# A change to a kernel

A Trainium2 kernel in Tile. Each change is traced through the code before it is run; then its result is given, and at the end why.

## The inputs

From the reference program:

~~~python
kernel_name = 'mk_gnn_resnorm_d1_gnn_r8_1e477b'
_drawn_inputs = setup_inputs
def setup_inputs(seed: int=0):
    np.random.seed(seed)
    _w = jnp.asarray
    def _rec_inputs():
        import jax
        import jax.numpy as jnp
        _gk = jax.random.key(seed)
        x = -8.776e-05 + 1 * jax.random.normal(jax.random.fold_in(_gk, 1), (1250, 512), jnp.float32)
        _s = jax.random.randint(jax.random.fold_in(_gk, 2), (10000,), 0, 1250, jnp.int32)
        _d = jax.random.randint(jax.random.fold_in(_gk, 3), (10000,), 0, 1250, jnp.int32)
        _loop = jnp.arange(1250, dtype=jnp.int32)
        src = jnp.concatenate([_s, _d, _loop])
        dst = jnp.concatenate([_d, _s, _loop])
        _o = jnp.argsort(dst, stable=True)
        src = src[_o]
        dst = dst[_o]
        return (x, src, dst)
    x, src, dst = _rec_inputs()
    def _L0_gnn_setup():
        import jax, jax.numpy as jnp
        import numpy as np
        N_NODES = 1250
        IN_F = 512
        OUT_F = 512
        N_EDGES = 20000
        GRID_SIZE = 5
        SPLINE_ORDER = 3
        ALPHA = 0.2
        def _grid():
            step = 2.0 / GRID_SIZE
            return jnp.arange(-SPLINE_ORDER, GRID_SIZE + SPLINE_ORDER + 1, dtype=jnp.float32) * step - 1.0
        def _b_splines(x, grid):
            x = x[..., None]
            bases = ((x >= grid[:-1]) & (x < grid[1:])).astype(x.dtype)
            for p in range(1, SPLINE_ORDER + 1):
                left = (x - grid[:-(p + 1)]) / (grid[p:-1] - grid[:-(p + 1)]) * bases[..., :-1]
                right = (grid[p + 1:] - x) / (grid[p + 1:] - grid[1:-p]) * bases[..., 1:]
                bases = left + right
            return bases
        key = jax.random.key(seed)
        k1, k2, k3, k4, k5, k6 = jax.random.split(key, 6)
        h = jax.random.normal(k1, (N_NODES, IN_F), dtype=jnp.float32)
        edge_index = jax.random.randint(k2, (2, N_EDGES), 0, N_NODES, dtype=jnp.int64)
        xav = float(np.sqrt(2.0 / (IN_F + OUT_F))) * 1.414
        W = jax.random.normal(k3, (IN_F, OUT_F), dtype=jnp.float32) * xav
        a = jax.random.normal(k4, (2 * OUT_F, 1), dtype=jnp.float32) * float(np.sqrt(2.0 / (2 * OUT_F + 1)))
        base_w = jax.random.normal(k5, (OUT_F, IN_F), dtype=jnp.float32) * xav
        n_coef = GRID_SIZE + SPLINE_ORDER
        spline_w = jax.random.normal(k6, (OUT_F, IN_F, n_coef), dtype=jnp.float32) * 0.1
        return {'h': h, 'W': W, 'a': a, 'base_w': base_w, 'spline_w': spline_w, 'edge_index': edge_index}
    _L0_gnn_all = _L0_gnn_setup()
    _L0_gnn_in = {k: v for k, v in _L0_gnn_all.items() if k in ('W', 'a', 'base_w', 'spline_w')}
    del _L0_gnn_all
    return {'x': x, 'src': src, 'dst': dst, 'L0_gnn_W': _L0_gnn_in['W'], 'L0_gnn_a': _L0_gnn_in['a'], 'L0_gnn_base_w': _L0_gnn_in['base_w'], 'L0_gnn_spline_w': _L0_gnn_in['spline_w']}
def setup_inputs(seed=0):
    import zlib
    import numpy as np
    out = dict(_drawn_inputs(seed))
    spreads = {}
    factors = {}
    for name, (base, spread) in spreads.items():
        noise = np.random.default_rng([zlib.crc32(name.encode()), seed]).standard_normal(out[name].shape)
        drawn = base * np.exp(spread * noise) if base else spread * noise
        out[name] = jnp.asarray(drawn.astype(out[name].dtype))
    for name, factor in factors.items():
        out[name] = (out[name] * factor).astype(out[name].dtype)
    return out
~~~

## The kernel

This version passes the check below. Parts that the changes do not touch are left out, as marked.

~~~python
import math
from contextlib import ExitStack
import concourse.bass as bass
import concourse.tile as tile
from concourse import mybir
from concourse.bass import ds
from concourse._compat import with_exitstack
FT = mybir.dt.float32
FR = mybir.dt.float32r
BF = mybir.dt.bfloat16
I32 = mybir.dt.int32
I16 = mybir.dt.int16
AF = mybir.ActivationFunctionType
OP = mybir.AluOpType
AX = mybir.AxisListType
PSUM = bass.MemoryType.PSUM
N = 1250
F = 512
E = 21250
NT = (E + 127) // 128
RC = (N + 127) // 128
FC = F // 128
WIN = 48
CB = 256
NB = (N + CB - 1) // CB
PAD_DST = 1 << 14
GROUPS = [[0, 1], [2, 3, 4, 5, 6, 7, 8, 9]]
PH1_DMA = True
BATCH = 12
def rows(q):
    return min(128, N - q * 128)
def win_base(t):
    c = (2 * t + 1) * 64 * N // E
    return max(0, min(N - WIN, c - WIN // 2))
@with_exitstack
def gat_kan(ctx: ExitStack, tc: tile.TileContext, x, xt, src, dst, wbase, wt, avec, wk, out):
# ... lines 37 to 42 left out
    with tc.If(rv < E):
        with tc.tile_pool(name="gen", bufs=1, space=bass.MemoryType.DRAM) as dp:
# ... lines 45 to 47 left out
def general_counts(tc, src, dst, cgen):
    nc = tc.nc
    with tc.tile_pool(name="gc", bufs=1) as cp, tc.tile_pool(name="gw", bufs=2) as wp, \
            tc.tile_pool(name="gp", bufs=1, space=PSUM) as pp:
        io = cp.tile([128, RC * 128], I32)
        nc.gpsimd.iota(io, pattern=[[1, RC * 128]], base=0, channel_multiplier=0)
# ... lines 54 to 58 left out
        for q0 in range(0, RC, 2):
            ps = [[pp.tile([128, 512], FT, name=f"gps{h}{b}") for b in range(3)] for h in range(2)]
# ... lines 61 to 64 left out
            with tc.For_i(0, NT, 1) as t:
                ii = wp.tile([128, 2], I32)
                nc.sync.dma_start(ii[:, 0:1], src[:, ds(t, 1)])
                nc.sync.dma_start(ii[:, 1:2], dst[:, ds(t, 1)])
                fi = wp.tile([128, 2], FT)
                nc.vector.tensor_copy(fi, ii)
                ohr = wp.tile([128, 256], BF)
                nc.vector.tensor_scalar(ohr, iof[:, q0 * 128:q0 * 128 + 256], fi[:, 0:1], None, op0=OP.is_equal)
                ohc = wp.tile([128, N], BF)
                nc.vector.tensor_scalar(ohc, iof[:, :N], fi[:, 1:2], None, op0=OP.is_equal)
                for h in range(2):
                    for b, (c0, w) in enumerate(spans):
                        nc.tensor.matmul(ps[h][b][:, :w], ohr[:, h * 128:(h + 1) * 128], ohc[:, c0:c0 + w],
                                         start=False, stop=False, skip_group_check=True)
            for h in range(2):
                cs = wp.tile([128, N], FT, name="gcs")
# ... lines 81 to 86 stand in the diff
        self.x, self.xt, self.src, self.dst, self.wbase = x, xt, src, dst, wbase
        self.wt, self.avec, self.wk, self.out, self.cgen, self.flag = wt, avec, wk, out, cgen, flag
        self.sfx = "" if cgen is None else "_g"
        self.fast = cgen is None
    def pool(self, ctx, name, **kw):
        return ctx.enter_context(self.tc.tile_pool(name=name + self.sfx, reuse_waits="tile", **kw))
    def bank(self, i, name):
        return self.pp.tile([128, 512], FT, name=name, tag=f"b{i}")
    def run(self):
        with ExitStack() as ctx:
            self.ctx = ctx
            self.pp = self.pool(ctx, "psum", bufs=1, space=PSUM)
            self.cp = self.pool(ctx, "const", bufs=1)
            self.consts()
            with ExitStack() as c1:
                self.c1 = c1
                self.p1 = self.pool(c1, "ph1", bufs=1)
# ... lines 104 to 110 stand in the diff
                self.phase2()
    def consts(self):
        nc, cp = self.nc, self.cp
        self.tsh = cp.tile([128, N], FT, name="tsh")
        self.sp = cp.tile([128, RC], FT, name="sp")
        self.ident = cp.tile([128, 128], FT, name="ident")
        self.acc = cp.tile([128, 16], FT, name="acc")
        nc.gpsimd.memset(self.acc, 0.0)
        self.bias = cp.tile([128, 8], FT, name="bias")
        for i, v in enumerate([1.5, 0.5, -0.5, -1.5, -2.0, 2.0, 2.0 * math.sqrt(3.0), 1e-5]):
# ... lines 121 to 127 stand in the diff
    def load_head(self, hp, tp):
        nc = self.nc
        if self.fast:
            self.di = hp.tile([128, NT], I32, name="di")
            self.si = hp.tile([128, NT], I32, name="si")
            self.wb = hp.tile([128, NT], I32, name="wb")
            nc.sync.dma_start(self.di, self.dst)
            nc.scalar.dma_start(self.si, self.src)
            nc.sync.dma_start(self.wb, bass.AP(tensor=self.wbase.tensor, offset=self.wbase.offset,
                                               ap=[[0, 128], [1, NT]]))
        self.av = tp.tile([128, FC, 2], FT, name="av")
        nc.sync.dma_start(self.av, self.avec)
# ... lines 140 to 147 stand in the diff
            self.io = hp.tile([128, 64, 2], BF, name="io")
            nc.gpsimd.iota(self.io, pattern=[[2, 64], [1, 2]], base=0, channel_multiplier=0,
                           allow_small_or_imprecise_dtypes=True)
# ... lines 151 to 176 stand in the diff
        dup = [128, NT, 2]
        self.cw = hp.tile(dup, BF, name="cw")
        nc.vector.tensor_tensor(self.cw, di[:, :, None].to_broadcast(dup), wb[:, :, None].to_broadcast(dup),
                                OP.subtract)
        ri = hp.tile([128, NT], I32, name="ri")
        qi = hp.tile([128, NT], I32, name="qi")
        nc.vector.tensor_single_scalar(ri, si, 127, op=OP.bitwise_and)
        nc.vector.tensor_single_scalar(qi, si, 7, op=OP.logical_shift_right)
        self.rd = hp.tile(dup, BF, name="rd")
        nc.vector.tensor_copy(self.rd, ri[:, :, None].to_broadcast(dup))
        gf = hp.tile([128, NT], FT, name="gf")
        nc.vector.tensor_scalar(gf, qi, 5.0, None, op0=OP.is_ge)
        ex = hp.tile([128, NT], FT, name="ex")
        nc.vector.tensor_scalar(ex, qi, 4.0, 127.0, op0=OP.mult, op1=OP.add)
        nc.vector.scalar_tensor_tensor(ri, gf, -20.0, ex, op0=OP.mult, op1=OP.add)
        nc.vector.tensor_single_scalar(qi, ri, 23, op=OP.logical_shift_left)
        wq = qi.bitcast(FT)
        self.wg = hp.tile([128, NT, 2, 2], BF, name="wg")
        nc.vector.tensor_tensor(self.wg[:, :, 1, :], wq[:, :, None].to_broadcast(dup),
                                gf[:, :, None].to_broadcast(dup), OP.mult)
        nc.vector.tensor_tensor(self.wg[:, :, 0, :], wq[:, :, None].to_broadcast(dup), self.wg[:, :, 1, :],
# ... lines 198 to 203 stand in the diff
                             skip_group_check=True)
    def onehots(self, op, t0, nb):
# ... lines 206 to 221 stand in the diff
            while c < c0 + WIN:
                b = c // CB
                w = min(c0 + WIN, (b + 1) * CB) - c
                o = self.pc[b][:, :2 * CB].rearrange("p (g c) -> p g c", g=2)
# ... lines 226 to 231 stand in the diff
        nc = self.nc
        ws = self.bank(0, "ws")
        for k in range(FC):
            for o in range(FC):
                nc.tensor.matmul(ws[:, 2 * k:2 * k + 2], self.wts[:, o, k * 128:(k + 1) * 128], self.av[:, o],
                                 start=(o == 0), stop=(o == FC - 1))
        self.wa = tp.tile([128, FC, 2], FT, name="wa")
        nc.scalar.copy(self.wa.rearrange("p k j -> p (k j)"), ws[:, :2 * FC])
    def logits_st(self, tp):
        nc = self.nc
        st = self.bank(1, "st")
        for q in range(RC):
            R = rows(q)
            for k in range(FC):
# ... lines 246 to 249 left out
        R = rows(RC - 1)
        nc.scalar.copy(sv[:, :2 * RC - 2], st[:, :2 * RC - 2])
        nc.scalar.copy(sv[:R, 2 * RC - 2:], st[:R, 2 * RC - 2:2 * RC])
    def logits_t(self, tp):
        nc = self.nc
        mn = tp.tile([128, 5], FT, name="mn")
        tb = []
        for b, (q0, q1) in enumerate([(0, 4), (4, 8), (8, 10)]):
            t = self.bank([0, 2, 1][b], f"tb{b}")
            w = 0
            for q in range(q0, q1):
                R = rows(q)
# ... lines 262 to 266 left out
    def logits_shift(self, mn, tb):
# ... lines 268 to 276 left out
        R = rows(RC - 1)
        nc.vector.tensor_scalar(self.sp[:, :RC - 1], self.sv[:, :RC - 1, 0], mn[:, 3:4], None, op0=OP.add)
        nc.vector.tensor_scalar(self.sp[:R, RC - 1:], self.sv[:R, RC - 1, 0:1], mn[:R, 3:4], None, op0=OP.add)
    def counts(self, q):
        nc = self.nc
        R = rows(q)
        if not self.fast:
            C = self.CC[:, q % 2, :N].bitcast(FT)
            nc.sync.dma_start(C[:R], self.cgen[q, :R, :])
            return C
        g, d = divmod(q, 5)
        C = self.CC[:, q % 2]
        full = NB - 1
        nc.vector.tensor_scalar(C[:R, :full * CB].rearrange("p (b c) -> p b c", c=CB), self.pk[:R, :full, g, :],
                                4 * d, 15, op0=OP.logical_shift_right, op1=OP.bitwise_and)
        w = N - full * CB
# ... lines 293 to 332 stand in the diff
        if w < 256:
            self.nc.gpsimd.memset(self.ath[:, :, w:].bitcast(FT), 0.0)
            self.nc.gpsimd.memset(self.atl[:, :, w:].bitcast(FT), 0.0)
# ... lines 336 to 355 stand in the diff
        nc.scalar.copy(self.agg[g][:, fc, o:o + w], ps[:, :w])
    def weights(self, ip, by_dma):
        nc = self.nc
        wh = self.wp.tile([128, 2, F], FR, name="wh")
        wl = self.wp.tile([128, 2, F], FR, name="wl")
        if by_dma:
            nc.gpsimd.dma_start(wh, self.wk[ip])
            nc.scalar.activation(wl, wh.bitcast(FT), AF.Copy, scale=-1.0)
            nc.gpsimd.dma_start(wl, self.wk[ip], accum_op=OP.add)
        else:
            wf = self.wp.tile([128, 2, F], FT, name="wf")
            nc.sync.dma_start(wf, self.wk[ip])
            nc.scalar.copy(wh, wf)
            nc.vector.tensor_tensor(wl, wf, wh, OP.subtract)
        return wh, wl
    def f_temps(self, g, it):
        nc = self.nc
        fc, c, o, n, cap = it
        if c == 4:
            fs = []
            for j in range(2):
                s = self.cl.tile([128, cap], FT, name="a" if j else "a2")[:, :n]
                nc.scalar.activation(s, self.agg[g][:, fc + j, o:o + n], AF.Silu)
                fs.append((s, -6.0))
            return fs
        u = self.agg[g][:, fc, o:o + n]
        a = self.cl.tile([128, cap], FT, name="a")[:, :n]
        a2 = self.cl.tile([128, cap], FT, name="a2")[:, :n]
        v2 = self.cl.tile([128, cap], FT, name="v2")[:, :n]
        b = self.bias
        nc.scalar.activation(a, u, AF.Abs, scale=2.5, bias=b[:, c:c + 1])
        nc.scalar.activation(a, a, AF.Abs, bias=b[:, 4:5])
        nc.scalar.activation(a, a, AF.Relu, scale=-1.0, bias=b[:, 5:6])
# ... lines 389 to 421 stand in the diff
        r = slice((q - piece[0]) * 128, (q - piece[0]) * 128 + R)
        (fh, fl), (wh, wl) = f[j], w
        p = ps[:R, :]
        nc.tensor.matmul(p, fh[:, r], wh[:, j], start=first, stop=False)
        nc.tensor.matmul(p, fh[:, r], wl[:, j], start=False, stop=False)
        nc.tensor.matmul(p, fl[:, r], wh[:, j], start=False, stop=last)
    def residual(self, q, ps, y, st, xf):
        nc = self.nc
        R = rows(q)
        nc.vector.scalar_tensor_tensor(y[:R], ps[:R, :], -1.0 / 6.0, xf[:R], op0=OP.mult, op1=OP.add,
                                       accum_out=st[:R, 0:1])
    def norm(self, q, y, st, jk):
        nc = self.nc
        R = rows(q)
        nc.vector.tensor_single_scalar(st[:R, 1:2], st[:R, 0:1], -1.0 / F, op=OP.mult)
        nc.scalar.activation(jk[:R], y[:R], AF.Square, bias=st[:R, 1:2], accum_out=st[:R, 2:3])
        nc.scalar.activation(st[:R, 3:4], st[:R, 2:3], AF.Sqrt, bias=self.bias[:R, 7:8], scale=1.0 / F)
        nc.vector.reciprocal(st[:R, 3:4], st[:R, 3:4])
        nc.vector.tensor_tensor(st[:R, 2:3], st[:R, 1:2], st[:R, 3:4], OP.mult)
        nc.scalar.activation(y[:R], y[:R], AF.Identity, bias=st[:R, 2:3], scale=st[:R, 3:4])
        nc.sync.dma_start(self.out[q * 128:q * 128 + R, :], y[:R])
    def phase1(self):
        nc = self.nc
        G0 = GROUPS[0]
        ce = ExitStack()
# ... lines 447 to 457 stand in the diff
                TA = sum(1 for t in range(NT) if win_base(t) < 256)
# ... lines 459 to 477 stand in the diff
                    for g in range(2):
# ... lines 479 to 623 stand in the diff
        qs = GROUPS[1]
        pieces = [qs[:4], qs[4:]]
# ... lines 626 to 691 stand in the diff
        nc.vector.tensor_scalar(C[:, :4 * CB].rearrange("p (b c) -> p b c", c=CB), self.pk[:, :4, 0, :],
                                4 * q, 15, op0=OP.logical_shift_right, op1=OP.bitwise_and)
        nc.vector.tensor_scalar(C[:, 4 * CB:], self.pk[:, 4, 0, :N - 4 * CB],
                                4 * q, 15, op0=OP.logical_shift_right, op1=OP.bitwise_and)
        jk = self.ck.tile([128, N], BF, name="jk")
        nc.scalar.activation(jk, C, AF.Identity, accum_out=acc[:, q:q + 1])
        nq = self.ck.tile([128, N], BF, name="nq")
        nc.vector.scalar_tensor_tensor(nq, C, 1.0, self.sym[:, q, :N], op0=OP.mult, op1=OP.not_equal,
                                       accum_out=acc[:, 10 + q:11 + q])
    def total(self):
        nc, acc = self.nc, self.acc
        tot = self.cp.tile([128, 2], FT, name="tot")
        nc.vector.tensor_reduce(tot[:, 0:1], acc[:, 0:RC], AX.X, OP.add)
# ... lines 705 to 713 left out
def layout(x, src, dst, L0_gnn_W, L0_gnn_a, L0_gnn_base_w, L0_gnn_spline_w):
# ... lines 715 to 719 left out
    W = np.asarray(L0_gnn_W)
# ... lines 721 to 724 left out
    for fc in range(FC):
# ... lines 726 to 733 left out
def kernel(**inputs):
# ... lines 735 to 741 left out
    for name, a in layout(**inputs).items():
        a = _np.ascontiguousarray(a)
        arrays[f"in_{name}_dram"] = a
        args.append(nc.dram_tensor(f"in_{name}_dram", a.shape, _mybir.dt.from_np(a.dtype), kind="ExternalInput").ap())
    for i, (shape, dtype) in enumerate(_OUTS):
        dt = _mybir.dt.from_np(_np.dtype(dtype))
        args.append(nc.dram_tensor(f"out_{i}_dram", shape, dt, kind="ExternalOutput").ap())
# ... lines 749 to 752 left out
~~~

## The check

Each version is built for the chip and then run in the instruction-level simulator with its race detector on. The run must end, and the outputs must be finite and agree with the reference within bounds. A version can fail by a data race, a semaphore race, a deadlock, NaN or inf, wrong values, a read of memory that it has not written, or a refusal by the build. The simulator fills memory that was never written with NaN and refuses most reads of bytes that still belong to an earlier tile. Tile gives a tile its slot at its first write; tiles of one tag take their slots in the order in which the code first writes them, while other ready work may be reordered; a deadlock over slots is found when the kernel is built.

## Change 1, to the kernel above

~~~diff
--- before.py
+++ after.py
@@ -81,6 +81,9 @@
                 for b, (c0, w) in enumerate(spans):
                     nc.vector.tensor_copy(cs[:, c0:c0 + w], ps[h][b][:, :w])
                 nc.sync.dma_start(cgen[q0 + h], cs)
+def drain(g):
+    for _ in g:
+        pass
 class Kernel:
     def __init__(self, tc, x, xt, src, dst, wbase, wt, avec, wk, out, cgen, flag):
         self.tc, self.nc = tc, tc.nc
@@ -104,7 +107,7 @@
                 self.phase1()
             with ExitStack() as c2:
                 self.cl = self.pool(c2, "cls2", bufs=3)
-                self.fp = self.pool(c2, "feat2", bufs=2)
+                self.fp = self.pool(c2, "feat2", bufs=5)
                 self.wp = self.pool(c2, "wts2", bufs=3)
                 self.lp = self.pool(c2, "ln", bufs=3)
                 self.ck = self.pool(c2, "chk", bufs=1)
@@ -121,7 +124,7 @@
             nc.gpsimd.memset(self.bias[:, i:i + 1], v)
         if self.fast:
             self.pk = cp.tile([128, NB, 2, CB], I32, name="pk")
-            self.sym = cp.tile([128, 2, RC * 128], BF, name="sym")
+            self.sym = cp.tile([128, 2, RC * 128], mybir.dt.uint8, name="sym")
         self.agg = [cp.tile([128, FC, 256], FT, name="agg0"), None]
         self.y0 = [cp.tile([128, F], FT, name=f"y0{i}") for i in GROUPS[0]]
         self.s0 = [cp.tile([128, 4], FT, name=f"s0{i}") for i in GROUPS[0]]
@@ -140,8 +143,9 @@
         self.wts = tp.tile([128, FC, F], FT, name="wts")
         nc.sync.dma_start(self.wts, self.wt.rearrange("(k p) i -> p k i", p=128))
         self.xts = tp.tile([128, FC, N], FT, name="xts")
-        for k in range(FC):
-            nc.sync.dma_start(self.xts[:, k], self.xt[k * 128:(k + 1) * 128, :])
+        xr = self.xt.rearrange("(k p) n -> p k n", p=128)
+        for c0, c1 in ((0, 640), (640, N)):
+            nc.sync.dma_start(self.xts[:, :, c0:c1], xr[:, :, c0:c1])
         jp = tp.tile([128, 128], I32, name="jp")
         nc.gpsimd.iota(jp, pattern=[[1, 128]], base=0, channel_multiplier=-1)
         if self.fast:
@@ -151,26 +155,27 @@
             self.zt = hp.tile([128, 512], BF, name="zt")
             nc.gpsimd.memset(self.zt, 0.0)
         nc.vector.tensor_scalar(self.ident, jp, 0.0, None, op0=OP.is_equal)
-    def load_h(self, p1):
-        nc = self.nc
-        self.hh = p1.tile([128, RC, F], FR, name="hh")
-        self.hl = p1.tile([128, RC, F], FR, name="hl")
+    def load_h(self):
+        nc = self.nc
+        self.hh = self.p1.tile([128, RC, F], FR, name="hh")
+        self.hl = self.p1.tile([128, RC, F], FR, name="hl")
         tick = self.cp.tile([1, 1], FT, name="tick")
         nc.gpsimd.tensor_copy(tick, self.xts[0:1, FC - 1, N - 1:N])
-        parts = [(0, 3), (3, 6), (6, 9), (9, 10)]
-        def ap(c0, c1):
+        self.hparts = []
+        for c0, c1 in ((0, 3), (3, 6), (6, 9), (9, 10)):
             if c1 == RC:
-                return self.x[c0 * 128:N, :], rows(RC - 1)
-            return self.x[c0 * 128:c1 * 128, :].rearrange("(c p) f -> p c f", p=128), 128
-        def dst(t, c0, c1, R):
-            return t[:R, c0] if c1 == RC else t[:R, c0:c1]
-        for c0, c1 in parts:
-            s, R = ap(c0, c1)
-            nc.gpsimd.dma_start(dst(self.hh, c0, c1, R), s)
-        for c0, c1 in parts:
-            s, R = ap(c0, c1)
-            nc.scalar.activation(dst(self.hl, c0, c1, R), dst(self.hh, c0, c1, R).bitcast(FT), AF.Copy, scale=-1.0)
-            nc.gpsimd.dma_start(dst(self.hl, c0, c1, R), s, accum_op=OP.add)
+                s, R = self.x[c0 * 128:N, :], rows(RC - 1)
+                h, l = self.hh[:R, c0], self.hl[:R, c0]
+            else:
+                s = self.x[c0 * 128:c1 * 128, :].rearrange("(c p) f -> p c f", p=128)
+                h, l = self.hh[:, c0:c1], self.hl[:, c0:c1]
+            nc.gpsimd.dma_start(h, s)
+            self.hparts.append((s, h, l))
+    def load_hl(self):
+        nc = self.nc
+        for s, h, l in self.hparts:
+            nc.scalar.activation(l, h.bitcast(FT), AF.Copy, scale=-1.0)
+            nc.gpsimd.dma_start(l, s, accum_op=OP.add)
     def prep_edges(self, hp):
         nc = self.nc
         di, si, wb = self.di, self.si, self.wb
@@ -198,6 +203,7 @@
                                 OP.subtract)
     def count_banks(self):
         nc = self.nc
+        self.kept = []
         self.pc = [self.bank(3 + b, f"pc{b}") for b in range(NB)]
         for b in range(NB):
             nc.tensor.matmul(self.pc[b][:, :2 * CB], self.zt[:, :128], self.zt[:, :2 * CB], start=True, stop=False,
@@ -206,16 +212,19 @@
         nc = self.nc
         io = self.io
         h = WIN // 2
+        ohc = op.tile([128, BATCH, h, 2], BF, name="ohc")
+        nc.vector.tensor_tensor(ohc[:, :nb], io[:, None, :h].to_broadcast([128, nb, h, 2]),
+                                self.cw[:, t0:t0 + nb, None, :].to_broadcast([128, nb, h, 2]), OP.is_equal)
+        yield 0.4
         ohr = op.tile([128, BATCH, 64, 2], BF, name="ohr")
         nc.vector.tensor_tensor(ohr[:, :nb], io[:, None].to_broadcast([128, nb, 64, 2]),
                                 self.rd[:, t0:t0 + nb, None, :].to_broadcast([128, nb, 64, 2]), OP.is_equal)
-        ohc = op.tile([128, BATCH, h, 2], BF, name="ohc")
-        nc.vector.tensor_tensor(ohc[:, :nb], io[:, None, :h].to_broadcast([128, nb, h, 2]),
-                                self.cw[:, t0:t0 + nb, None, :].to_broadcast([128, nb, h, 2]), OP.is_equal)
+        yield 0.9
         rhs = op.tile([128, BATCH, 2, WIN], BF, name="rhs")
         for g in range(2):
             nc.vector.tensor_tensor(rhs[:, :nb, g].rearrange("p t (j k) -> p t j k", k=2), ohc[:, :nb],
                                     self.wg[:, t0:t0 + nb, g, None, :].to_broadcast([128, nb, h, 2]), OP.mult)
+            yield 0.4
         for i in range(nb):
             c0 = win_base(t0 + i)
             c = c0
@@ -226,6 +235,10 @@
                 nc.tensor.matmul(o[:, :, c - b * CB:c - b * CB + w], ohr[:, i].rearrange("p j k -> p (j k)"),
                                  rhs[:, i, :, c - c0:c - c0 + w], start=False, stop=False, skip_group_check=True)
                 c += w
+        for b in range(NB):
+            if b not in self.kept and all(win_base(t) >= (b + 1) * CB for t in range(t0 + nb, NT)):
+                self.keep_bank(b)
+                self.kept.append(b)
     def keep_bank(self, b):
         self.nc.scalar.copy(self.pk[:, b].rearrange("p g c -> p (g c)"), self.pc[b][:, :2 * CB])
     def logits_w(self, tp):
@@ -293,40 +306,45 @@
         nc.vector.tensor_scalar(C[:R, full * CB:N], self.pk[:R, full, g, :w],
                                 4 * d, 15, op0=OP.logical_shift_right, op1=OP.bitwise_and)
         return C
-    def soft_a(self, q, C):
+    def soft_tm(self, q, C):
         nc = self.nc
         R = rows(q)
         Z = self.sm.tile([128, N], FT, name="Z")
         nc.vector.scalar_tensor_tensor(Z[:R], C[:R, :N], 1.0, self.tsh[:R], op0=OP.min, op1=OP.mult)
         return Z
-    def soft_b(self, q, C, Z):
-        nc = self.nc
+    def soft_max(self, q, Z):
         R = rows(q)
         mz = self.sm.tile([128, 4], FT, name="mz")
-        nc.vector.tensor_scalar(Z[:R], Z[:R], self.sp[:R, q:q + 1], None, op0=OP.add, op1=OP.max,
-                                accum_out=mz[:R, 0:1])
+        self.nc.vector.tensor_scalar(Z[:R], Z[:R], self.sp[:R, q:q + 1], None, op0=OP.add, op1=OP.max,
+                                     accum_out=mz[:R, 0:1])
+        return mz
+    def soft_exp(self, q, Z, mz):
+        nc = self.nc
+        R = rows(q)
         nc.vector.tensor_single_scalar(mz[:R, 1:2], mz[:R, 0:1], -0.2, op=OP.mult)
+        nc.vector.scalar_tensor_tensor(Z[:R], Z[:R], 0.2, Z[:R], op0=OP.mult, op1=OP.max)
         nc.vector.scalar_tensor_tensor(mz[:R, 1:2], mz[:R, 0:1], -1.0, mz[:R, 1:2], op0=OP.mult, op1=OP.min)
-        return mz
-    def soft_c(self, q, C, Z, mz):
-        nc = self.nc
-        R = rows(q)
-        nc.vector.scalar_tensor_tensor(Z[:R], Z[:R], 0.2, Z[:R], op0=OP.mult, op1=OP.max)
         nc.scalar.activation(Z[:R], Z[:R], AF.Exp, bias=mz[:R, 1:2])
-    def soft_d(self, q, C, Z, mz):
-        nc = self.nc
-        R = rows(q)
-        A = self.p1.tile([128, RC * 128], FT, name="A")
+    def soft_a(self, q, C, Z, mz):
+        nc = self.nc
+        R = rows(q)
+        A = self.sm.tile([128, RC * 128], FT, name="A")
         nc.gpsimd.memset(A[:, N:], 0.0)
         nc.vector.scalar_tensor_tensor(A[:R, :N], C[:R, :N], 1.0, Z[:R], op0=OP.mult, op1=OP.mult,
                                        accum_out=mz[:R, 2:3])
-        nc.vector.tensor_single_scalar(mz[:R, 3:4], mz[:R, 2:3], 0.5, op=OP.max)
-        nc.vector.reciprocal(mz[:R, 3:4], mz[:R, 3:4])
-        dg = self.sm.tile([128, 128], FT, name="dg")
-        nc.vector.tensor_scalar(dg[:R, :R], self.ident[:R, :R], mz[:R, 3:4], None, op0=OP.mult)
         if self.fast and q >= len(GROUPS[0]):
             nc.scalar.activation(Z[:R], C[:R, :N], AF.Identity, accum_out=self.acc[:R, q:q + 1])
-        return A, dg
+        return A
+    def soft_den(self, q, mz):
+        nc = self.nc
+        R = rows(q)
+        nc.vector.tensor_single_scalar(mz[:R, 3:4], mz[:R, 2:3], 0.5, op=OP.max)
+        yield 0.1
+        nc.vector.reciprocal(mz[:R, 3:4], mz[:R, 3:4])
+        yield 0.1
+        self.dg = self.sm.tile([128, 128], FT, name="dg")
+        nc.vector.tensor_scalar(self.dg[:R, :R], self.ident[:R, :R], mz[:R, 3:4], None, op0=OP.mult)
+        yield 0.2
     def at_tiles(self, w):
         self.ath = self.sm.tile([128, RC, 256], FR, name="ath")
         self.atl = self.sm.tile([128, RC, 256], FR, name="atl")
@@ -336,20 +354,24 @@
     def trans(self, q, A, dg, off, banks):
         nc = self.nc
         R = rows(q)
+        los = []
         for i, (b0, b1) in enumerate(((0, 4), (4, 8), (8, 10))):
             tr = self.bank(banks[i % len(banks)], "tr").rearrange("p (b r) -> p b r", b=4)
             for b in range(b0, b1):
                 nc.tensor.matmul(tr[:, b - b0, :R], A[:R, b * 128:(b + 1) * 128], dg[:R, :R], start=True, stop=True)
             hi = self.ath[:, b0:b1, off:off + R]
             nc.scalar.copy(hi, tr[:, :b1 - b0, :R])
-            nc.vector.tensor_tensor(self.atl[:, b0:b1, off:off + R], tr[:, :b1 - b0, :R], hi, OP.subtract)
-    def aggregate(self, g, q0, w, fc, bank):
+            los.append((self.atl[:, b0:b1, off:off + R], tr[:, :b1 - b0, :R], hi))
+        return los
+    def trans_lo(self, lo):
+        self.nc.vector.tensor_tensor(lo[0], lo[1], lo[2], OP.subtract)
+    def aggregate(self, g, q0, w, fc, bank, ath, atl):
         nc = self.nc
         ps = self.bank(bank, "ag")
         l = slice(fc * 128, (fc + 1) * 128)
         for cb in range(RC):
             K = rows(cb)
-            for i, (h, a) in enumerate([(self.hh, self.ath), (self.hl, self.ath), (self.hh, self.atl)]):
+            for i, (h, a) in enumerate([(self.hh, ath), (self.hl, ath), (self.hh, atl)]):
                 nc.tensor.matmul(ps[:, :256], h[:K, cb, l], a[:K, cb, :],
                                  start=(cb == 0 and i == 0), stop=(cb == RC - 1 and i == 2))
         o = (q0 - GROUPS[g][0]) * 128
@@ -389,33 +411,73 @@
         nc.scalar.activation(a2, a, AF.Square)
         nc.scalar.activation(v2, a, AF.Square, scale=-math.sqrt(3.0), bias=b[:, 6:7])
         return u, a, a2, v2
-    def f_chain(self, it, t):
+    def f_chain(self, it, t, res):
         nc = self.nc
         fc, c, o, n, cap = it
+        d = n / 1000 + 0.1
         if c == 4:
-            return t
+            res += t
+            return
         u, a, a2, v2 = t
         f1 = self.cl.tile([128, cap], FT, name="f1")[:, :n]
         nc.vector.scalar_tensor_tensor(a2, a2, -1.0, a, op0=OP.mult, op1=OP.mult)
+        yield d
         nc.vector.tensor_tensor(v2, v2, a, OP.mult)
+        yield d
         nc.vector.scalar_tensor_tensor(v2, v2, 4.0, a2, op0=OP.subtract, op1=OP.max)
+        yield d
         nc.vector.scalar_tensor_tensor(f1, u, (c + 4) * 0.4 - 2.2, v2, op0=OP.is_ge, op1=OP.mult)
+        yield d
         nc.vector.tensor_tensor(v2, v2, f1, OP.subtract)
-        return [(v2, 1.0), (f1, 1.0)]
-    def f_split(self, it, fs):
-        nc = self.nc
+        yield d
+        res += [(v2, 1.0), (f1, 1.0)]
+    def f_hi(self, it, fs):
         fc, c, o, n, cap = it
         res = []
         for j, (f, scl) in enumerate(fs):
             fh = self.fp.tile([128, cap], FR, name=f"fh{j}")[:, :n]
             fl = self.fp.tile([128, cap], FR, name=f"fl{j}")[:, :n]
-            nc.scalar.activation(fh, f, AF.Copy, scale=scl)
+            self.nc.scalar.activation(fh, f, AF.Copy, scale=scl)
+            res.append((fh, fl))
+        return res
+    def f_lo(self, it, fs, res):
+        nc = self.nc
+        for (f, scl), (fh, fl) in zip(fs, res):
             if scl == 1.0:
                 nc.vector.tensor_tensor(fl, f, fh, OP.subtract)
             else:
                 nc.vector.scalar_tensor_tensor(fl, f, scl, fh, op0=OP.mult, op1=OP.subtract)
-            res.append((fh, fl))
-        return res
+            yield it[3] / 1000 + 0.1
+    def features(self, g, items, weights, multiply):
+        n = len(items)
+        T = {0: self.f_temps(g, items[0])}
+        prev = None
+        weights(0)
+        for i in range(n + 1):
+            if i + 1 < n:
+                T[i + 1] = self.f_temps(g, items[i + 1])
+            weights(i + 1)
+            fs = []
+            ch = self.f_chain(items[i], T.pop(i), fs) if i < n else iter(())
+            lo = self.f_lo(*prev[1:]) if prev else iter(())
+            seq = [ch, ch, lo, ch, lo, ch, ch]
+            for k in seq:
+                for y in [next(k, None)]:
+                    if y is not None:
+                        yield y
+                if k is lo and prev is not None:
+                    prev[0] -= 1
+                    if prev[0] == 0:
+                        for y in ch:
+                            yield y
+                        multiply(i - 1, prev[3])
+                        prev = None
+                        lo = None
+            for y in ch:
+                yield y
+            if i < n:
+                res = self.f_hi(items[i], fs)
+                prev = [2, items[i], fs, res]
     def products(self, ps, piece, q, f, w, j, first, last):
         nc = self.nc
         R = rows(q)
@@ -447,11 +509,11 @@
         self.CC = self.p1.tile([128, 2, RC * 128], I32, name="CC")
         hp = self.pool(ce, "head", bufs=1, side="right")
         op = self.pool(ce, "oh", bufs=2, side="right")
-        cA = []
         with ExitStack() as ct:
             tp = self.pool(ct, "logit", bufs=1, side="right")
             self.load_head(hp, tp)
-            self.load_h(self.p1)
+            self.load_h()
+            bA, bB = [], []
             if self.fast:
                 self.prep_edges(hp)
                 self.count_banks()
@@ -459,19 +521,14 @@
                 bA = [(t, min(BATCH, TA - t)) for t in range(0, TA, BATCH)]
                 bB = [(t, min(BATCH, NT - t)) for t in range(TA, NT, BATCH)]
             self.logits_w(tp)
-            if self.fast:
-                for t0, nb in bA[:2]:
-                    self.onehots(op, t0, nb)
+            for b in bA:
+                drain(self.onehots(op, *b))
             self.logits_st(tp)
             mn, tb = self.logits_t(tp)
-            if self.fast:
-                for t0, nb in bA[2:]:
-                    self.onehots(op, t0, nb)
             self.logits_shift(mn, tb)
             if self.fast:
                 p0 = hp.tile([128, 2, CB], FT, name="p0")
                 nc.scalar.copy(p0.rearrange("p g c -> p (g c)"), self.pc[0])
-                self.keep_bank(0)
                 pt = self.bank(0, "pt")
                 pt4 = pt.rearrange("p (k g r) -> p k g r", k=2, g=2)
                 for k in range(2):
@@ -479,145 +536,128 @@
                         nc.tensor.transpose(pt4[:, k, g], p0[:, g, k * 128:(k + 1) * 128], self.ident)
                 pti = hp.tile([128, 2, 2, 128], I32, name="pti")
                 nc.scalar.copy(pti.rearrange("p k g r -> p (k g r)"), pt)
-                self.onehots(op, *bB.pop(0))
                 C2 = self.CC.rearrange("p k (q r) -> p k q r", r=128)
                 for q in range(RC):
                     g, d = divmod(q, 5)
                     nc.vector.tensor_scalar(C2[:, :, q, :], pti[:, :, g, :], 4 * d, 15, op0=OP.logical_shift_right,
                                             op1=OP.bitwise_and)
-                for k in range(2):
-                    nc.scalar.copy(self.sym[:, k], C2[:, k].rearrange("p q r -> p (q r)"))
-                Cs = [C2[:, k].rearrange("p q r -> p (q r)") for k in range(2)]
+                Cs = [self.CC[:, k] for k in range(2)]
             else:
                 Cs = [self.counts(q) for q in G0]
-                bB = []
+            self.load_hl()
         self.sm = self.pool(self.c1, "sm", bufs=2)
         self.cl = self.pool(self.c1, "cls1", bufs=3)
         self.fp = self.pool(self.c1, "feat1", bufs=2)
-        self.wp = self.pool(self.c1, "wts1", bufs=2)
-        Zs = [self.soft_a(0, Cs[0])]
-        mzs = [self.soft_b(0, Cs[0], Zs[0])]
-        self.soft_c(0, Cs[0], Zs[0], mzs[0])
-        Zs.append(self.soft_a(1, Cs[1]))
-        mzs.append(self.soft_b(1, Cs[1], Zs[1]))
-        A0 = self.soft_d(0, Cs[0], Zs[0], mzs[0])
-        self.soft_c(1, Cs[1], Zs[1], mzs[1])
+        self.wp = self.pool(self.c1, "wts1", bufs=3)
+        Zs = [self.soft_tm(q, Cs[q]) for q in G0]
+        mzs = [self.soft_max(q, Zs[q]) for q in G0]
+        for q in G0:
+            self.soft_exp(q, Zs[q], mzs[q])
         self.at_tiles(256)
-        self.trans(0, *A0, 0, [1, 2])
-        if bB:
-            self.onehots(op, *bB.pop(0))
-        A1 = self.soft_d(1, Cs[1], Zs[1], mzs[1])
-        self.trans(1, *A1, 128, [1, 2])
+        los = []
+        for q in G0:
+            A = self.soft_a(q, Cs[q], Zs[q], mzs[q])
+            drain(self.soft_den(q, mzs[q]))
+            los.append(self.trans(q, A, self.dg, q * 128, [[0, 1, 2], [3, 0, 1]][q]))
+        if self.fast:
+            for k in range(2):
+                nc.scalar.copy(self.sym[:, k], self.CC[:, k])
+        for l in los:
+            for lo in l:
+                self.trans_lo(lo)
         for fc in range(FC):
-            self.aggregate(0, 0, 256, fc, [0, 1][fc % 2])
+            self.aggregate(0, 0, 256, fc, [3, 0][fc % 2], self.ath, self.atl)
         pairs = [(fc, c) for fc in range(FC) for c in range(4)] + [(0, 4), (2, 4)]
         items = [(fc, c, 0, 256, 256) for fc, c in pairs]
         NP = len(items)
-        st = {"W": {}, "T": {}, "F": {}, "S": {}}
-        ps = [self.bank(2, "kan0"), self.bank(1, "kan1")]
-        def W(i):
-            if i < NP:
-                st["W"][i] = self.weights(i, PH1_DMA)
-        def T(i):
-            if i < NP:
-                st["T"][i] = self.f_temps(0, items[i])
-        def CH(i):
-            if i < NP:
-                st["F"][i] = self.f_chain(items[i], st["T"].pop(i))
-        def SP(i):
-            if i < NP:
-                st["S"][i] = self.f_split(items[i], st["F"].pop(i))
-        def MM(i):
-            f, w = st["S"].pop(i), st["W"].pop(i)
+        Ws = {}
+        ps = [self.bank(1, "kan0"), self.bank(2, "kan1")]
+        def weights(i):
+            for k in (i, i + 1):
+                if k < NP and k not in Ws:
+                    Ws[k] = self.weights(k, PH1_DMA)
+        def multiply(i, f):
+            w = Ws[i]
             for j in range(2):
                 for q in G0:
                     self.products(ps[q], G0, q, f, w, j, i == 0 and j == 0, i == NP - 1 and j == 1)
-        self.kp = 0
-        def pair_a():
-            i = self.kp
-            if i >= NP:
-                return
-            T(i + 1)
-            CH(i)
-        def pair_b():
-            i = self.kp
-            if i >= NP:
-                return
-            SP(i)
-            W(i + 1)
-            MM(i)
-            self.kp += 1
-        W(0)
-        T(0)
-        nbB = len(bB)
-        done = 0
-        while bB:
-            t0, nb = bB.pop(0)
-            self.onehots(op, t0, nb)
-            done += 1
-            last = t0 + nb - 1
-            for b in range(1, NB):
-                if (b not in cA) and (not bB or all(win_base(t) >= (b + 1) * CB for t in range(last + 1, NT))):
-                    self.keep_bank(b)
-                    cA.append(b)
-            if done % 3 != 0:
-                pair_a()
-                pair_b()
+        feat = self.features(0, items, weights, multiply)
+        def hots():
+            for b in bB:
+                yield from self.onehots(op, *b)
+        def both(a, b, lead, ratio):
+            ta, tb = 0.0, lead
+            for y in a:
+                ta += y
+                while tb < ta * ratio:
+                    y = next(b, None)
+                    if y is None:
+                        tb = 1e9
+                        break
+                    tb += y
+        both(hots(), feat, 5.0, 1.0)
         ce.close()
         n1 = sum(rows(q) for q in GROUPS[1])
         self.agg[1] = self.pool(self.ctx, "agg", bufs=1, side="right").tile([128, FC, n1], FT, name="agg1")
         qs = GROUPS[1]
-        subs = [qs[i:i + 2] for i in range(0, len(qs), 2)]
-        left = max(1, NP - 2 - self.kp)
-        per = left / (len(qs) - 0.5)
-        want = 0.0
         pend = []
-        Cn = self.counts(qs[0])
-        Zn = self.soft_a(qs[0], Cn)
-        agb = [5, 6]
-        trb = [3, 4]
-        nag = 0
-        def run_pend(k):
-            nonlocal nag
-            for _ in range(min(k, len(pend))):
-                g, q0, w, fc, ath, atl = pend.pop(0)
-                keep = self.ath, self.atl
-                self.ath, self.atl = ath, atl
-                self.aggregate(g, q0, w, fc, agb[nag % 2])
-                self.ath, self.atl = keep
-                nag += 1
-        for sub in subs:
-            w = sum(rows(q) for q in sub)
-            for k, q in enumerate(sub):
-                C, Z = Cn, Zn
-                want += per
-                mz = self.soft_b(q, C, Z)
-                self.soft_c(q, C, Z, mz)
-                go = self.kp + 1 <= want
-                if go:
-                    pair_a()
-                if q + 1 < RC:
-                    Cn = self.counts(q + 1)
-                    Zn = self.soft_a(q + 1, Cn)
-                A = self.soft_d(q, C, Z, mz)
-                if go:
-                    pair_b()
-                run_pend(1)
-                if k == 0:
-                    self.at_tiles(w)
-                self.trans(q, *A, k * 128, trb)
-                while self.kp + 1 <= want:
-                    pair_a()
-                    pair_b()
-                run_pend(1)
-            pend += [(1, sub[0], w, fc, self.ath, self.atl) for fc in range(FC)]
-        while pend or self.kp < NP:
-            if self.kp < NP:
-                pair_a()
-                pair_b()
-            run_pend(1)
+        agb = [5, 6, 0]
+        self.nag = 0
+        def pop(k):
+            for _ in range(k):
+                if pend:
+                    self.aggregate(*pend[0][:4], agb[self.nag % 3], *pend[0][4:])
+                    self.nag += 1
+                    pend.pop(0)
+        def soft():
+            C = self.counts(qs[0])
+            yield 0.8
+            Z = self.soft_tm(qs[0], C)
+            yield 1.4
+            los = []
+            for k, q in enumerate(qs):
+                mz = self.soft_max(q, Z)
+                yield 1.4
+                pop(1)
+                self.soft_exp(q, Z, mz)
+                yield 1.6
+                for lo in los:
+                    self.trans_lo(lo)
+                    yield 0.5
+                if k % 2 == 0:
+                    if k:
+                        sub = qs[k - 2:k]
+                        w = sum(rows(r) for r in sub)
+                        pend.extend([(1, sub[0], w, fc, self.ath, self.atl) for fc in range(FC)])
+                    self.at_tiles(sum(rows(r) for r in qs[k:k + 2]))
+                pop(1)
+                if k + 1 < len(qs):
+                    C1 = self.counts(qs[k + 1])
+                    yield 0.8
+                    Z1 = self.soft_tm(qs[k + 1], C1)
+                    yield 1.4
+                A = self.soft_a(q, C, Z, mz)
+                yield 1.4
+                pop(1)
+                yield from self.soft_den(q, mz)
+                los = self.trans(q, A, self.dg, (k % 2) * 128, [3, 4, 7])
+                if k + 1 < len(qs):
+                    C, Z = C1, Z1
+            for lo in los:
+                self.trans_lo(lo)
+                yield 0.5
+            sub = qs[-2:]
+            w = sum(rows(r) for r in sub)
+            pend.extend([(1, sub[0], w, fc, self.ath, self.atl) for fc in range(FC)])
+        both(soft(), feat, 0.0, 0.35)
+        k = 0
+        for y in feat:
+            k += 1
+            if k % 4 == 0:
+                pop(1)
+        pop(FC)
         for i, q in enumerate(G0):
-            nc.sync.dma_start(self.y0[i], self.x[q * 128:(q + 1) * 128, :])
+            nc.gpsimd.dma_start(self.y0[i], self.x[q * 128:(q + 1) * 128, :])
             self.residual(q, ps[i], self.y0[i], self.s0[i], self.y0[i])
     def phase2(self):
         nc = self.nc
@@ -626,66 +666,53 @@
         q0 = qs[0]
         pairs = [(fc, c) for fc in range(FC) for c in range(4)] + [(0, 4), (2, 4)]
         NP = len(pairs)
+        order = []
+        for ip in range(NP - 2):
+            order += [(ip, p) for p in range(2)]
+        order += [(NP - 2, 0), (NP - 1, 0), (NP - 2, 1), (NP - 1, 1)]
+        NI = len(order)
+        ps = {q: self.bank([3, 4, 7, 5, 6, 0, 1, 2][i], f"kq{q}") for i, q in enumerate(qs)}
+        Ws, hold = {}, {}
         items = []
-        for ip in range(NP - 2):
-            items += [(ip, p) for p in range(2)]
-        items += [(NP - 2, 0), (NP - 1, 0), (NP - 2, 1), (NP - 1, 1)]
-        NI = len(items)
-        ps = {q: self.bank([5, 6, 3, 4, 7, 0, 2, 1][i], f"kq{q}") for i, q in enumerate(qs)}
-        Ws, Ts, Fs, Ss = {}, {}, {}, {}
-        def spec(i):
-            ip, p = items[i]
+        for ip, p in order:
             fc, c = pairs[ip]
-            n = sum(rows(q) for q in pieces[p])
-            return fc, c, (pieces[p][0] - q0) * 128, n, 512
-        def W(ip):
-            if ip < NP and ip not in Ws:
-                Ws[ip] = self.weights(ip, False)
-        def T(i):
-            if i < NI:
-                Ts[i] = self.f_temps(1, spec(i))
-        def CH(i):
-            if i < NI:
-                Fs[i] = self.f_chain(spec(i), Ts.pop(i))
-        W(0)
-        W(1)
-        T(0)
-        T(1)
-        CH(0)
-        for i in range(NI):
-            T(i + 2)
-            CH(i + 1)
-            Ss[i] = self.f_split(spec(i), Fs.pop(i))
-            ip, p = items[i]
+            items.append((fc, c, (pieces[p][0] - q0) * 128, sum(rows(q) for q in pieces[p]), 512))
+        def weights(i):
+            if i >= NI:
+                return
+            for k in (order[i][0], order[i][0] + 1):
+                if k < NP and k not in Ws:
+                    Ws[k] = self.weights(k, False)
+        def multiply(i, f):
+            ip, p = order[i]
             if i < NI - 4:
-                for q in pieces[p]:
-                    for j in range(2):
-                        self.products(ps[q], pieces[p], q, Ss[i], Ws[ip], j, ip == 0 and j == 0, False)
-                if p == 1:
-                    W(ip + 2)
-                Ss.pop(i)
-            elif ip == NP - 1:
-                for q in pieces[p]:
-                    for k in (i - 1, i):
-                        for j in range(2):
-                            self.products(ps[q], pieces[p], q, Ss[k], Ws[items[k][0]], j, False,
-                                          k == i and j == 1)
-                    if p == 0 and q == pieces[0][0]:
-                        for k, q1 in enumerate(GROUPS[0]):
-                            jk = self.lp.tile([128, F], FT, name="jk")
-                            self.norm(q1, self.y0[k], self.s0[k], jk)
-                    R = rows(q)
-                    xf = self.lp.tile([128, F], FT, name="xf")
-                    nc.sync.dma_start(xf[:R], self.x[q * 128:q * 128 + R, :])
-                    y = self.lp.tile([128, F], FT, name="y")
-                    s = self.lp.tile([128, 4], FT, name="s")
-                    self.residual(q, ps[q], y, s, xf)
-                    jk = self.lp.tile([128, F], FT, name="jk")
-                    self.norm(q, y, s, jk)
+                for j in range(2):
+                    for q in pieces[p]:
+                        self.products(ps[q], pieces[p], q, f, Ws[ip], j, ip == 0 and j == 0, False)
+            else:
+                hold[i] = f
             if self.fast and i in (8, 12):
                 self.verify(0 if i == 8 else 1)
             if self.fast and i == 16:
                 self.total()
+        drain(self.features(1, items, weights, multiply))
+        for k, q in enumerate(GROUPS[0]):
+            jk = self.lp.tile([128, F], FT, name="jk")
+            self.norm(q, self.y0[k], self.s0[k], jk)
+        for p in range(2):
+            for q in pieces[p]:
+                for i in (NI - 4 + 2 * p, NI - 3 + 2 * p):
+                    for j in range(2):
+                        self.products(ps[q], pieces[p], q, hold[i], Ws[order[i][0]], j, False,
+                                      i % 2 == 1 and j == 1)
+                R = rows(q)
+                xf = self.lp.tile([128, F], FT, name="xf")
+                nc.sync.dma_start(xf[:R], self.x[q * 128:q * 128 + R, :])
+                y = self.lp.tile([128, F], FT, name="y")
+                s = self.lp.tile([128, 4], FT, name="s")
+                self.residual(q, ps[q], y, s, xf)
+                jk = self.lp.tile([128, F], FT, name="jk")
+                self.norm(q, y, s, jk)
     def verify(self, q):
         nc, acc = self.nc, self.acc
         C = self.ck.tile([128, N], I32, name="C")
~~~

### Trace

1. The diff, hunk by hunk.
- `drain` added; `feat2` goes from 2 to 5 bufs; `sym` becomes uint8.
- `xts` is loaded by two column-range DMAs; `load_h` is split and `load_hl` moves later.
- `count_banks` gains `kept`; `onehots` becomes a generator and calls `keep_bank` itself (banks b3 to b7, `pk`).
- Softmax is split into `soft_tm`, `soft_max`, `soft_exp`, `soft_a`, `soft_den`; `A` moves from `p1` (1 buf) to `sm` (2 bufs).
- `trans` defers the lo subtraction to `trans_lo`; `aggregate` takes `ath`, `atl`.
- `f_chain`, `f_hi`, `f_lo` and a `features` generator replace the old pair helpers.
- `phase1`: new order, `wts1` 2 to 3 bufs, trans banks `[[0, 1, 2], [3, 0, 1]]`, aggregate banks `[3, 0]`, `kan0`/`kan1` on b1/b2, group 1 on `[3, 4, 7]` and `[5, 6, 0]`.
- `phase2`: new bank list, `hold`, final products after `drain`.

2. The PSUM pool. `bank` gives `tag=f"b{i}"` in a pool with `bufs=1`, so each tag has one slot. A new tile of a tag can be written only after every access to the previous tile of that tag has run. `count_banks` makes `self.pc` on banks `3 + b`, with NB = 5, so pc0 is b3 and pc4 is b7.

3. Is b3 free when group 0 now uses it? pc0 is read by `keep_bank(0)` and by the `p0` copy. `keep_bank(0)` fires when all remaining tiles have `win_base(t) >= 256`. `TA` counts tiles with `win_base(t) < 256`, and `win_base` does not decrease, so after the last batch of `bA` the condition holds. With c = (2t+1)·80000//21250, c < 280 gives t ≤ 36, so TA = 37. At t = 36, c = 274 and the window is 250 to 298, spanning pc0 and pc1. No `bB` tile starts below 256, so pc0 has no later writer. Both reads come before `trans`, and b3 is free in time.

4. Group 0 transposes, run by hand. Inside `trans`, chunk i takes `banks[i % len(banks)]`, writes `tr` by matmul, copies `hi` on ScalarE, and appends `(atl slice, tr slice, hi)` to `los` with no read by VectorE yet.
- q = 0, banks `[0, 1, 2]`: blocks 0 to 3 in b0 (call it T00), blocks 4 to 7 in b1 (T01), blocks 8 and 9 in b2 (T02).
- q = 1, banks `[3, 0, 1]`: blocks 0 to 3 in b3 (T10), blocks 4 to 7 in b0 (T11), blocks 8 and 9 in b1 (T12).
The loop `for l in los: for lo in l: self.trans_lo(lo)` stands after both trips. So T11 takes tag b0 while T00 still has a reader later in the code, and T12 takes b1 while T01 does.

5. Does that form a cycle? T11's matmul needs the b0 slot, which is released after `trans_lo` of T00. That instruction reads `lo[1]` (T00) and `lo[2]` (`ath[:, 0:4, 0:128]`, written by the q = 0 copy) and writes `atl[:, 0:4, 0:128]`. Both inputs are produced in the q = 0 trip. Nothing it needs comes from T11 or T12. The q = 1 copies write `ath[:, b0:b1, 128:256]`, other columns. The three q = 0 `trans_lo` calls are also the first VectorE work on `atl` in code order. `trans_lo` is VectorE work and T11 and T12 are first written by matmuls, so `trans_lo` of T00 and T01 can run while T11 and T12 wait. One dependence remains open: if reads of `ath` were tracked per whole tile, `trans_lo` of T00 would wait on the q = 1 copy from T11, and that is a cycle. The slices interleave (blocks 0 to 3, columns 0:128, against blocks 4 to 7, columns 128:256), but in bytes per partition the first spans elements 0 to 895 and T11's copy starts at 4·256 + 128 = 1152; these are apart. For T01, the read spans blocks 4 to 7, elements 1024 to 1919. T12's copy starts at 8·256 + 128 = 2176, apart as well. T11's copy overlaps that span but waits only on T00's release. Even range-level tracking resolves in order T00, T11, T01, T12. The cycle does not follow from the printed lines.

6. The `features` generator, trip i = 0. `prev` is None, `lo = iter(())`; the chain yields five times, `fs` is filled by the trailing `for y in ch`, then `f_hi` runs. Trip 1: `seq` holds ch, ch, lo, ch, lo. Each `next(lo)` emits one subtraction; at the second, `prev[0]` reaches 0, ch is finished and `multiply(0, …)` runs. Trip n: ch is empty, both lo steps still run and `multiply(n-1)` follows. For `c == 4`, `res += t` extends `fs` in place at the first `next`. Both `fl` tiles are written before `multiply`.

7. Weight slots in phase 1. `weights(0)` loads k = 0, 1; trip 0's `weights(1)` adds k = 2; trip 1's `weights(2)` adds k = 3 before `multiply(0)` in code. With 3 bufs, `wh` 3 waits for release of `wh` 0, which follows `multiply(0)`. That needs `fl` 0 and `Ws[0]`, none of which depends on weights 3. The DMA stays pending while the other work is scheduled. In phase 2, `order[i][0] + 1` keeps at most pairs ip to ip+2 live; at the end only 16 and 17 are held.

8. `cl` slots (3 bufs). At trip i, temps i+1 are written while i is in chain and `v2` of i-1 awaits `f_lo`: three `v2` tiles. For silu items, tags `a` and `a2` are held until `f_lo`: items 15, 16, 17 make three. In phase 2, items 32 to 35 are silu: at trip 33, tiles 32, 33, 34 are live; trip 34 writes 35 after `f_lo(32)`. Three slots suffice. `hold` keeps four `fh`/`fl` sets against 5 bufs.

9. Group 1 softmax. `trans` on b3, b4, b7 follows `hots()`, whose last batch keeps every remaining bank because `all` over an empty range is true. Each `los` is consumed before the next `trans`. `ath` has 2 slots: at k = 2 four aggregates are queued and popped by k = 3 (pops at k = 2 twice, k = 3 twice), before the third tile at k = 4. `C` alternates `CC[:, q % 2]`; `counts(q+1)` writes the other half before `soft_a(q)`. The `sym` copy reads `CC` before `counts(2)` overwrites it.

10. Space in phase 1. `A` grows from 5120 to 10240 bytes, `wts1` by 8192 (wh, wl 4096 each); `sym` shrinks by 2560; net +10752 bytes. Large residents: hh, hl 40960; CC 10240; pk 10240; ath, atl 2 × 20480 = 40960; Z 10000; A 10240; wts1 24576; cls1 12288; feat1 8192; tsh 5000; agg0 4096; y0 4096; sym 2560; together 183448. Right side before `ce.close()`: oh 2 × (3072 + 1152 + 2304) = 13056; head about di, si, wb, ri, qi, gf, ex 7 × 668 = 4676, cw, rd 1336, wg 1336, io 256, zt 1024, p0 2048, pti 2048 = 12724. Small tiles (ident 512, dg 1024, others) add about 1800. The total is about 211030 against roughly 212992 usable by the Trainium skill, SBUF — State Buffer, a margin near 1.9 KiB before padding. After `ce.close()`, agg1 needs 4 × 994 × 4 = 15904, less than was freed.

11. Operands. `scalar.copy` int32 to uint8 in SBUF and a uint8 input to the fp32 VectorE compare carry counts 0 to 15 exactly. `trans_lo` has one PSUM input.

12. Weighing. No certain fault was found. The riskiest access is T11 on b0 with T00's reader placed later in code; it closes because `trans_lo` needs only q = 0 data. The thin SBUF margin is the second risk. The forecast is a pass, with a slot deadlock or a space refusal possible.

Verdict before the run: it passes the check (chance of passing: 50 in 100).

### Result

The version deadlocked.

~~~text
DeadlockException: Deadlock detected!
Tile wh_1057 (needed by I-1059, InstDMACopy from kernel.py::384) is waiting for a slot of tag 'wh' (without tag= or offset=, a tile's tag is its name) of pool 'wts1' (bufs=3); all of that tag's slots are held by wh_859, wh_918, wh_997.
If the tiles on a line above must be live at the same time, raise bufs= for their tag or give some of them another tag.
  line 776, in kernel: with _tile.TileContext(nc) as tc:
~~~

## Trying a fix

Step 7 found the inverted order and wrongly dismissed it: in trip i, `weights(i + 1)` first writes `wh` i+2 before `multiply(i - 1)`, four sets against `bufs=3` of `wts1`. The numbers lie too far apart for sets 0 to 2, so early inversions resolved. Loading one set fewer keeps three.

~~~diff
--- before.py
+++ after.py
@@ -574,5 +574,5 @@
         ps = [self.bank(1, "kan0"), self.bank(2, "kan1")]
         def weights(i):
-            for k in (i, i + 1):
+            for k in (i,):
                 if k < NP and k not in Ws:
                     Ws[k] = self.weights(k, PH1_DMA)
~~~

In trip i, set i+1 is now the newest, so sets i-1, i and i+1 fill the three slots, and the write of set i+1 follows `multiply(i - 2)` in code order. No reordering is needed, and no bytes are added to a nearly full SBUF. Phase 2 already keeps three sets, because each serves two items. Remaining risks are a refusal over space and a later slot wait or race hidden by this deadlock. Chance of passing: 66 in 100.

The patched version passed the check.

The run confirms that one set fewer in phase 1 clears the deadlock; the patched version was not run on a chip. It does not test why this inversion did not resolve while the early ones did. The patch cures the fault and keeps three `wts1` slots, but gives up the load of set i+2 in trip i. "No reordering is needed" holds for the weights, not for b0 and b1, reused before `trans_lo` in code.

## Why change 1 failed

The message gives the rule: tiles of a tag that are live together need that many bufs. Counted in code order, a fourth weight set is written while three still have matmuls ahead. The printed code shows no data dependence of `multiply` on the waiting DMA, and the message does not say why the builder could not defer it.

The earlier kernel was protected by its order: `W(i + 1)` then `MM(i)` kept two live sets in two slots.

On a chip. The build stops while the instructions are being ordered, so no program exists and nothing reaches a chip.

The trace in hindsight. Step 7 reached the place and closed it wrongly with "The DMA stays pending while the other work is scheduled." It assumed that the builder always defers a first write that has no slot, which no printed line promises. It also ran only trips 0 and 1, while every middle trip leaned on that assumption. Step 12 left the weight slots out of its ranking.

Step 8 overcounts harmlessly in phase 1: item 15 is not a silu item, and its `a` and `a2` are last read in trip 15, before item 17 is written in trip 16, so two tiles of each tag are live there, not three. TA = 37, the spans of step 5, the subtotal of 183448 bytes and the three live pairs of phase 2 hold. The b0 and b1 reuse before `trans_lo` and the thin SBUF margin both stand in the patched version, so neither made the build fail. A reader placed later in code is therefore not always fatal.

To carry over. When a change moves or deepens a prefetch in a software-pipelined loop, count in code order the tiles of that tag written before the oldest one's last reader, on a middle trip. A count above `bufs` is a leading deadlock risk, even where no data cycle is visible.
